# A change to a kernel

A Trainium2 kernel in raw Bass. Each change is traced through the code before it is run; then its result is given, and at the end why.

## The inputs

From the reference program:

~~~python
kernel_name = 'mk_vit_tower_cls_d1_tok_img1024_r4_d1f42b'
~~~

The reference program's inputs, by name, type and shape:

~~~text
x: float32 [64, 3, 96, 96]
cls_tok: float32 [1, 1, 256]
L0_tok_W: float32 [768, 256]
L0_tok_b: float32 [256]
L0_tok_cls_token: float32 [1, 1, 256]
L0_tok_pos_embedding: float32 [1, 37, 256]
L0_tok_gamma: float32 [256]
L0_tok_beta: float32 [256]
L0_attn_norm_scale: float32 [256]
L0_attn_norm_bias: float32 [256]
L0_attn_in_proj_w: float32 [256, 1184]
L0_attn_A_log: float32 [16]
L0_attn_dt_bias: float32 [16]
L0_attn_bcB_scale: float32 [64]
L0_attn_bcC_scale: float32 [64]
L0_attn_B_bias: float32 [64]
L0_attn_C_bias: float32 [64]
L0_attn_theta_w: float32 [256, 32]
L0_attn_D: float32 [16]
L0_attn_out_proj_w: float32 [512, 256]
L0_ffn_gate_w: float32 [8, 256]
L0_ffn_gate_up_proj: float32 [8, 2048, 256]
L0_ffn_down_proj: float32 [8, 256, 1024]
~~~

## The kernel

This version passes the check below. Parts that the changes do not touch are left out, as marked.

~~~python
import concourse.bass as bass
from concourse import mybir
from concourse.alu_op_type import AluOpType as ALU
from contextlib import ExitStack
import numpy as np
BATCH, CH, IMG, PATCH = 64, 3, 96, 16
E = 256
HP = IMG // PATCH
NP = HP * HP
D = CH * PATCH * PATCH
L = NP + 2
G3 = 3
R = G3 * L
NT = -(-BATCH // G3)
LAST = (BATCH - G3 * (NT - 1)) * L
TOK = BATCH * L
INNER, STATE, HEADS = 512, 64, 16
HD = INNER // HEADS
HALF = STATE // 2
SMALL = 2 * STATE + 2 * HEADS + HALF
PROJ = 2 * INNER + 2 * STATE + 2 * HEADS
DC, KC, YC = D // 128, E // 128, INNER // 128
NE, FF = 8, 1024
FC = FF // 128
HFF = FF // 2
ST = TOK * 2 // 128 + NE - 1
RECW = E + NE
CW = E
ACC = TOK + 128
WEXP = KC * 2 * FF + FC * E
SLOTS = 3
PIECES = 2 * NT
PIECE = -(-NE * WEXP // PIECES)
OFF_GU, OFF_DN = 0, KC * 2 * FF
PRODUCTS = [(0, 0), (0, 1), (1, 0)]
f32, i32, f32r = mybir.dt.float32, mybir.dt.int32, mybir.dt.float32r
ACT = mybir.ActivationFunctionType
AX = mybir.AxisListType
TWO_PI = 2.0 * np.pi
MAGIC = 1.5 * 2.0 ** 23
PI_HI = float(np.float32(6.28125))
PI_MD = float(np.float32(TWO_PI - 6.28125))
PI_LO = float(TWO_PI - 6.28125 - np.float32(TWO_PI - 6.28125))
PI_IN = 3.1415925
CONST = {}
def constants():
    k = np.arange(128)
    kk, ss = np.meshgrid(k, k, indexing="ij")
    same = (kk // L == ss // L) & (kk < R) & (ss < R)
    parts = [
        ("ident", np.eye(128)),
        ("causal", same & (kk < ss)),
        ("upto", same & (kk <= ss)),
        ("after", same & (kk > ss)),
        ("shift", same & (kk == ss + 1)),
# ... lines 56 to 75 left out
    ]
    at = 0
    for name, a in parts:
        CONST[name] = (at, at + a.shape[1])
        at += a.shape[1]
    return np.concatenate([np.asarray(a, np.float32) for _, a in parts], 1)
CONSTS = constants()
def program(nc, patches, base_a, base_b, gammas, betas, w_tok, w_in, w_theta, norm_cols, head_rows,
            bc_rows, w_out, w_gate, w_experts, consts, out):
    rec = nc.dram_tensor("records", (ACC, RECW), f32, kind="Internal").ap()
    acc = nc.dram_tensor("accumulator", (ACC, E), f32, kind="Internal").ap()
    parts = [nc.dram_tensor("weights_" + n, (128, PIECES * PIECE), f32, kind="Internal").ap() for n in ("high", "low")]
    with ExitStack() as top:
        def sb(ctx, name, shape, dt=f32):
            return ctx.enter_context(nc.sbuf_tensor(name, shape, dt))
        def sems(names):
            return {n: top.enter_context(nc.semaphore(n)) for n in names.split()}
        ps = top.enter_context(nc.psum_tensor("ps", [128, 8, 512], f32))
# ... lines 94 to 100 left out
            a, b = CONST[name]
            return cst[0:rows, a:b]
        with ExitStack() as mid:
            keep = dict(
                xz=sb(mid, "xz", [128, NT, 2 * INNER]),
                rot=sb(mid, "rot", [128, NT, 2, STATE]), loga=sb(mid, "loga", [128, NT, HEADS]),
                coef=sb(mid, "coef", [128, NT, HEADS]), diag=sb(mid, "diag", [128, NT, HEADS]))
            cut = dict(sems("whole_in0 whole_in1 high_ok low_ok high_out0 high_out1 low_out0 low_out1"),
                       whole=sb(mid, "whole_piece", [128, 2, PIECE]), high=sb(mid, "high_piece", [128, 2, PIECE], f32r))
            with ExitStack() as first:
                small = sb(first, "small", [128, NT, SMALL])
                with ExitStack() as ctx:
                    embed_and_project(nc, ctx, sb, sems, ps, cst, c, keep, small, cut, parts, w_experts, rec, acc, patches,
                                      base_a, base_b, gammas, betas, w_tok, w_in, w_theta, norm_cols, bc_rows, consts)
                with ExitStack() as ctx:
                    scan_coefficients(nc, ctx, sb, sems, ps, c, keep, small, head_rows)
            with ExitStack() as ctx:
                mix_tokens(nc, ctx, sb, sems, ps, c, keep, cut, parts, w_experts, rec, logits, acc, w_out, w_gate)
        with ExitStack() as ctx:
            wts = sb(ctx, "wts", [128, SLOTS, 2 * WEXP], f32r)
            wload = sems("wdma w_ready")
            with ExitStack() as inner:
                route(nc, inner, sb, sems, ps, c, logits, slot_row, tab, upto_e, onehot, rec, wts, wload, parts)
            experts(nc, ctx, sb, sems, ps, c, slot_row, tab, upto_e, onehot, rec, acc, wts, wload, parts, out)
def lag(eng, sem, i, n):
    if not isinstance(i, int) or i >= n:
        eng.wait_ge(sem, i - n + 1)
def settle(eng, sem):
    eng.sem_inc(sem, 1)
def row(t, i, rows=R):
    return t[0:rows, bass.ds(i, 1), :].rearrange("p o n -> p (o n)")
def live(i):
    return not isinstance(i, int) or 0 <= i < NT
def steps(eng, step, ahead, behind):
    lo = (behind + 3) // 2 * 2
    hi = (NT - ahead) // 2 * 2
    for n in range(-ahead, lo):
        step(n, n % 2)
    pairs(eng, step, lo, hi)
    for n in range(hi, NT + behind):
        step(n, n % 2)
def pairs(eng, step, first, last):
    assert (last - first) % 2 == 0 and first % 2 == 0
    with eng.Fori(first // 2, last // 2) as j:
        step(2 * j, 0)
        step(2 * j + 1, 1)
def load_piece(sp, cut, w_experts, p, b):
    if not isinstance(p, int) or p >= 2:
        sp.wait_ge(cut[f"low_out{b}"], 8 * (p - b))
    sp.dma_start(cut["whole"][:, b, :], w_experts[:, bass.ds(p * PIECE, PIECE)]).then_inc(cut[f"whole_in{b}"], 16)
def store_piece(sp, cut, parts, p, b):
    sp.wait_ge(cut["high_ok"], p + 1)
    sp.dma_start(parts[0][:, bass.ds(p * PIECE, PIECE)], cut["high"][:, b, :].bitcast(f32)).then_inc(cut[f"high_out{b}"], 16)
    sp.wait_ge(cut["low_ok"], p + 1)
    sp.dma_start(parts[1][:, bass.ds(p * PIECE, PIECE)], cut["whole"][:, b, :]).then_inc(cut[f"low_out{b}"], 16)
def high_of_piece(nc, act, cut, p, b):
    act.wait_ge(cut[f"whole_in{b}"], 8 * (p + 2 - b))
    if not isinstance(p, int) or p >= 2:
        act.wait_ge(cut[f"high_out{b}"], 8 * (p - b))
    nc.scalar.activation(cut["high"][:, b, :], cut["whole"][:, b, :], ACT.Copy).then_inc(cut["high_ok"], 1)
def low_of_piece(nc, dve, cut, p, b):
    dve.wait_ge(cut["high_ok"], p + 1)
    nc.vector.tensor_tensor(cut["whole"][:, b, :], cut["whole"][:, b, :], cut["high"][:, b, :].bitcast(f32),
                            ALU.subtract).then_inc(cut["low_ok"], 1)
def embed_and_project(nc, ctx, sb, sems, ps, cst, c, keep, small, cut, parts, w_experts, rec, acc, patches,
                      base_a, base_b, gammas, betas, w_tok, w_in, w_theta, norm_cols, bc_rows, consts):
# ... lines 167 to 189 left out
    empty = sb(ctx, "empty", [128, RECW])
    s = sems("passed_a wload tokload base_ok patch0 patch1 embedded pre_ok st1 mv1_ok var1_ok mean1_ok rs1_ok m1 n1 n2 "
             "hid_ok st2 mv2_ok var2_ok rcp_ok var3_ok rs2_ok u_ok ux_ok xt_ps xt_ok proj_ok silu_ok small_ok bcw_ok "
             "ms_ok rms_ok bn0 bn_ok hu_ok hu_out0 hu_out1 empty0 empty_out")
    patch, hu_out = [s["patch0"], s["patch1"]], [s["hu_out0"], s["hu_out1"]]
    tok = [ps[0:R, b, 0:E] for b in range(2)]
    tps = [ps[:, 2 + b, 0:4 * R].rearrange("p (a r) -> p a r", a=4) for b in range(2)]
    XP, ZP, SP_ = ps[0:R, 4, :], ps[0:R, 5, :], ps[0:R, 6, 0:SMALL]
    with nc.Block() as block:
        @block.sync
        def _(sp):
            sp.dma_start(pin[:, 0, :], patches[0]).then_inc(patch[0], 16)
            sp.dma_start(wt[:], w_tok).then_inc(s["tokload"], 16)
            sp.dma_start(pin[:, 1, :], patches[1]).then_inc(patch[1], 16)
            for dst, src in ((base[0:R, :], base_a), (pre[0:R, :], base_b), (cst[:], consts), (gam[0:R, :], gammas),
                             (bet[0:R, :], betas), (ncol[:], norm_cols), (wi[:], w_in), (wth[:], w_theta),
                             (bcr[0:R], bc_rows)):
                sp.dma_start(dst, src).then_inc(s["wload"], 16)
            def store_hu(i, b):
                sp.wait_ge(s["hu_ok"], i + 1)
                rows = LAST if isinstance(i, int) and i == NT - 1 else R
                sp.dma_start(acc[bass.ds(i * R, rows), :], hu[0:rows, b, :]).then_inc(hu_out[b], 16)
            def step(n, b):
                if live(n + 4) and not (isinstance(n, int) and n + 4 < 2):
                    sp.wait_ge(s["embedded"], n + 3)
                    sp.dma_start(pin[:, b, :], patches[bass.ds(n + 4, 1)].rearrange("o p n -> p (o n)")).then_inc(patch[b], 16)
                if live(n + 1):
                    load_piece(sp, cut, w_experts, n + 1, 1 - b)
                    store_hu(n + 1, 1 - b)
                if live(n):
                    store_piece(sp, cut, parts, n, b)
            steps(sp, step, 4, 0)
            sp.wait_ge(s["empty0"], 1)
            sp.dma_start(rec[TOK:ACC, :], empty[:]).then_inc(s["empty_out"], 16)
            sp.dma_start(acc[TOK:ACC, :], empty[:, 0:E]).then_inc(s["empty_out"], 16)
            sp.wait_ge(s["empty_out"], 32)
            for o in hu_out:
                sp.wait_ge(o, 16 * (NT // 2))
        @block.tensor
        def _(pe):
            ident = c("ident", 128)[0:R, 0:R]
            def embed(i, b):
                pe.wait_ge(patch[b], 8 * (i + 2 - b))
                lag(pe, s["pre_ok"], i, 2)
                for k in range(DC):
                    last = nc.tensor.matmul(tok[b], pin[:, b, k * R:(k + 1) * R], wt[:, k, :],
                                            start=(k == 0), stop=(k == DC - 1))
                last.then_inc(s["embedded"], 1)
            def turn(i, b):
                pe.wait_ge(s["ux_ok"], i + 1)
                lag(pe, s["xt_ok"], i, 2)
                for a in range(4):
                    last = nc.tensor.transpose(tps[b][:, a, :], ux[0:R, b, a // 2, (a % 2) * 128:(a % 2) * 128 + 128], ident)
                last.then_inc(s["xt_ps"], 1)
            def step(n, b):
                if live(n + 2):
                    embed(n + 2, b)
                if live(n + 1):
                    turn(n + 1, 1 - b)
                if live(n):
                    pe.wait_ge(s["xt_ok"], n + 1)
                    lag(pe, s["silu_ok"], n, 1)
                    lag(pe, s["small_ok"], n, 1)
                    if isinstance(n, int) and n == 0:
                        pe.wait_ge(s["wload"], 16 * 9)
                    for k in range(KC):
                        x = xt[:, b, 2 + k, :]
                        first, end = k == 0, k == KC - 1
                        nc.tensor.matmul(XP, x, wi[:, k, 0:INNER], start=first, stop=end)
                        nc.tensor.matmul(ZP, x, wi[:, k, INNER:2 * INNER], start=first, stop=end)
                        nc.tensor.matmul(SP_[:, 0:SMALL - HALF], x, wi[:, k, 2 * INNER:], start=first, stop=end)
                    for k in range(KC):
                        last = nc.tensor.matmul(SP_[:, SMALL - HALF:], xt[:, b, k, :], wth[:, k, :], start=(k == 0),
                                                stop=(k == KC - 1))
                    last.then_inc(s["proj_ok"], 1)
            pe.wait_ge(s["tokload"], 16)
            steps(pe, step, 2, 0)
        @block.vector
        def _(dve):
            v = nc.vector
            v.memset(empty[:], 0.0).then_inc(s["empty0"], 1)
            dve.wait_ge(s["wload"], 16 * 9)
            v.tensor_tensor(base[0:R, :], base[0:R, :], pre[0:R, :], ALU.add).then_inc(s["base_ok"], 1)
            dve.wait_ge(s["base_ok"], 1)
# ... lines 274 to 327 left out
                v.tensor_copy(row(small, i)[:, 2 * STATE:], SP_[:, 2 * STATE:]).then_inc(s["small_ok"], 1)
                dve.wait_ge(s["bcw_ok"], i + 1)
                for a in range(2):
                    last = v.tensor_tensor_reduce(out=junk[0:R, a, :], in0=bcw[0:R, a, :], in1=bcw[0:R, a, :], scale=1.0 / STATE,
                                                  scalar=1e-6, op0=ALU.mult, op1=ALU.add, accum_out=ms[0:R, a:a + 1])
                last.then_inc(s["ms_ok"], 1)
            def norm_small(i, b):
                if not live(i):
                    return
                dve.wait_ge(s["rms_ok"], i + 1)
                for a in range(2):
                    last = v.scalar_tensor_tensor(out=bcw[0:R, a, :], in0=bcw[0:R, a, :], scalar=ms[0:R, a:a + 1],
                                                  in1=bcr[0:R, a, :], op0=ALU.mult, op1=ALU.mult)
                last.then_inc(s["bn0"], 1)
                dve.wait_ge(s["bn0"], i + 1)
                v.tensor_tensor(row(small, i)[:, 0:2 * STATE], bcw[0:R].rearrange("p a n -> p (a n)"),
                                bcr[0:R, 2:4, :].rearrange("p a n -> p (a n)"), ALU.add).then_inc(s["bn_ok"], 1)
            def step(n, b):
                take_small(n - 1, 1 - b)
                statistics(n + 2, b)
                norm_small(n - 1, 1 - b)
                tokenizer_norm(n + 2, b)
                if live(n):
                    low_of_piece(nc, dve, cut, n, b)
                mixer_norms(n + 2, b)
            steps(dve, step, 2, 1)
        @block.gpsimd
        def _(pool):
            g = nc.gpsimd
            half = c("neghalf")
            pool.wait_ge(s["wload"], 16 * 9)
            def step(n, b):
                if live(n - 1):
                    pool.wait_ge(s["ms_ok"], n)
                    g.tensor_tensor(ms[0:R, :], ms[0:R, :], half.to_broadcast([R, 2]), ALU.pow).then_inc(s["rms_ok"], 1)
                if live(n + 2):
                    i = n + 2
                    r1, r2 = rs1[0:R, b:b + 1], rs2[0:R, b, :]
                    pool.wait_ge(s["var1_ok"], i + 1)
                    g.tensor_tensor(r1, r1, half, ALU.pow).then_inc(s["rs1_ok"], 1)
                    pool.wait_ge(s["var3_ok"], i + 1)
                    g.tensor_tensor(r2, r2, half.to_broadcast([R, 2]), ALU.pow).then_inc(s["rs2_ok"], 1)
                    pool.wait_ge(s["ux_ok"], i + 1)
                    if not isinstance(i, int) or i >= 2:
                        pool.wait_ge(hu_out[b], 8 * (i - b))
                    g.tensor_tensor(hu[0:R, b, :], hid[0:R, b, :], ux[0:R, b, 0, :], ALU.add).then_inc(s["hu_ok"], 1)
            steps(pool, step, 2, 1)
        @block.scalar
        def _(act):
            a = nc.scalar
            def step(n, b):
                if live(n + 1):
                    i, q = n + 1, 1 - b
                    act.wait_ge(s["xt_ps"], i + 1)
                    lag(act, s["proj_ok"], i, 2)
                    a.activation(xt[:, q, 0:2, :], tps[q][:, 0:2, :], ACT.Copy)
                    for k in range(KC):
                        last = a.activation(xt[:, q, 2 + k, :], tps[q][:, 2 + k, :], ACT.Identity, scale=ncol[:, 0, k:k + 1],
                                            bias=ncol[:, 1, k:k + 1])
                    last.then_inc(s["xt_ok"], 1)
                if live(n):
                    act.wait_ge(s["proj_ok"], n + 1)
                    a.activation(row(keep["xz"], n)[:, 0:INNER], XP, ACT.Silu)
                    a.activation(row(keep["xz"], n)[:, INNER:], ZP, ACT.Silu).then_inc(s["silu_ok"], 1)
                    high_of_piece(nc, act, cut, n, b)
            act.wait_ge(s["wload"], 16 * 9)
            steps(act, step, 1, 0)
def scan_coefficients(nc, ctx, sb, sems, ps, c, keep, small, head_rows):
    NH = NT * HEADS
    NA = NT * 2 * HALF
    hr = sb(ctx, "hr", [128, 3, HEADS])
    ea = sb(ctx, "ea", [128, HEADS])
    dtv = sb(ctx, "dtv", [128, NT, HEADS])
    ab = sb(ctx, "ab", [128, NT, HEADS])
    el = sb(ctx, "el", [128, NT, HEADS])
    cn = sb(ctx, "cn", [128, NT, HEADS])
    cx = sb(ctx, "cx", [128, NT, HEADS])
    dm = sb(ctx, "dm", [128, NT])
    th = sb(ctx, "th", [128, NT, HALF])
    ang = sb(ctx, "ang", [128, NT, 2, HALF])
    kf = sb(ctx, "kf", [128, NT, 2, HALF])
    ra = sb(ctx, "ra", [128, NT, HALF])
    rb = sb(ctx, "rb", [128, NT, HALF])
    rc = sb(ctx, "rc", [128, NT, HALF])
    rd = sb(ctx, "rd", [128, NT, HALF])
    bc = sb(ctx, "bc", [128, NT, STATE])
    gtt = sb(ctx, "gtt", [128, NT])
    s = sems("hload dchain abs_in abs_ok soft_ok sig_ok ea_ok cx_ok theta_ok phi_ok shift_ok ang_ok sin_ok pchain rotc_ok")
    phi = [ps[0:R, q, 0:NT // 2 * HALF].rearrange("p (t n) -> p t n", n=HALF) for q in range(2)]
    sh = ps[0:R, 2, 0:NH].rearrange("p (t n) -> p t n", n=HEADS)
    HT = NT // 2
# ... lines 419 to 422 left out
    with nc.Block() as block:
        @block.sync
        def _(sp):
            sp.dma_start(hr[0:R], head_rows).then_inc(s["hload"], 16)
        @block.scalar
        def _(act):
            a = nc.scalar
            act.wait_ge(s["hload"], 16)
            a.activation(r(ea), hr[0:R, 0, :], ACT.Exp).then_inc(s["ea_ok"], 1)
            a.activation(r(el), small[0:R, :, 2 * STATE + HEADS:2 * STATE + 2 * HEADS], ACT.Exp, scale=-1.0).then_inc(s["sig_ok"], 1)
            act.wait_ge(s["abs_in"], 1)
            a.activation(r(ab), r(dtv), ACT.Abs).then_inc(s["abs_ok"], 1)
            act.wait_ge(s["abs_ok"], 1)
            a.activation(r(ab), r(ab), ACT.Exp, scale=-1.0).then_inc(s["abs_ok"], 1)
            act.wait_ge(s["abs_ok"], 2)
            a.activation(r(ab), r(ab), ACT.Ln, bias=1.0).then_inc(s["soft_ok"], 1)
            act.wait_ge(s["ang_ok"], 1)
            a.activation(r(ang), r(ang), ACT.Sin).then_inc(s["sin_ok"], 1)
        @block.tensor
        def _(pe):
            pe.wait_ge(s["theta_ok"], 1)
            for q in range(2):
                last = nc.tensor.matmul(phi[q], c("upto")[:, 0:R], th[0:R, q * HT:(q + 1) * HT, :], start=True, stop=True)
            last.then_inc(s["phi_ok"], 1)
            pe.wait_ge(s["cx_ok"], 1)
            nc.tensor.matmul(sh, c("shift")[:, 0:R], r(cx), start=True, stop=True).then_inc(s["shift_ok"], 1)
        @block.vector
        def _(dve):
            v = nc.vector
            n = [0]
            def link(ins):
                n[0] += 1
                ins.then_inc(s["dchain"], 1)
                dve.wait_ge(s["dchain"], n[0])
            dve.wait_ge(s["hload"], 16)
            v.tensor_tensor(r(dtv), small[0:R, :, 2 * STATE:2 * STATE + HEADS], over_tiles(hr[0:R, 1, :], HEADS), ALU.add).then_inc(s["abs_in"], 1)
            dve.wait_ge(s["sig_ok"], 1)
            link(v.tensor_scalar_add(r(el), r(el), 1.0))
            link(v.reciprocal(r(el), r(el)))
            dve.wait_ge(s["soft_ok"], 1)
            link(v.scalar_tensor_tensor(out=r(dtv), in0=r(dtv), scalar=0.0, in1=r(ab), op0=ALU.max, op1=ALU.add))
            link(v.reduce_sum(r(dm), r(dtv), AX.X))
            link(v.tensor_scalar(r(dm), r(dm), 1.0 / HEADS, None, ALU.mult))
            v.tensor_tensor(r(th), small[0:R, :, SMALL - HALF:SMALL], dm[0:R, :, None].to_broadcast([R, NT, HALF]), ALU.mult).then_inc(s["theta_ok"], 1)
            link(v.tensor_tensor(r(cn), r(dtv), r(el), ALU.mult))
            link(v.tensor_scalar(r(el), r(el), -1.0, 1.0, ALU.mult, ALU.add))
            v.tensor_tensor(r(cx), r(dtv), r(el), ALU.mult).then_inc(s["cx_ok"], 1)
            dve.wait_ge(s["ea_ok"], 1)
            link(v.tensor_tensor(r(keep["loga"]), r(dtv), over_tiles(r(ea), HEADS), ALU.mult))
            link(v.tensor_scalar(r(keep["loga"]), r(keep["loga"]), -1.0, None, ALU.mult))
            dve.wait_ge(s["phi_ok"], 1)
            for q in range(2):
                v.tensor_scalar_add(ang[0:R, q * HT:(q + 1) * HT, 0, :], phi[q], float(np.pi / 2))
                last = v.tensor_copy(ang[0:R, q * HT:(q + 1) * HT, 1, :], phi[q])
            link(last)
            link(v.tensor_scalar(r(kf), r(ang), 1.0 / TWO_PI, MAGIC, ALU.mult, ALU.add))
            link(v.tensor_scalar(r(kf), r(kf), MAGIC, None, ALU.subtract))
            for part in (PI_HI, PI_MD, PI_LO):
                link(v.scalar_tensor_tensor(out=ang[0:R].rearrange("p t a n -> p (t a n)"),
                                            in0=kf[0:R].rearrange("p t a n -> p (t a n)"), scalar=-part,
                                            in1=ang[0:R].rearrange("p t a n -> p (t a n)"), op0=ALU.mult, op1=ALU.add))
            v.tensor_scalar(r(ang), r(ang), PI_IN, -PI_IN, ALU.min, ALU.max).then_inc(s["ang_ok"], 1)
            dve.wait_ge(s["shift_ok"], 1)
            link(v.tensor_tensor(r(keep["coef"]), r(cn), sh, ALU.add))
            dve.wait_ge(s["sin_ok"], 1)
            re, im = small[0:R, :, 0:HALF], small[0:R, :, HALF:STATE]
            co, si = ang[0:R, :, 0, :], ang[0:R, :, 1, :]
            v.tensor_tensor(r(ra), re, co, ALU.mult)
            link(v.tensor_tensor(r(rb), im, si, ALU.mult))
            v.tensor_tensor(keep["rot"][0:R, :, 0, 0:HALF], r(ra), r(rb), ALU.subtract)
            v.tensor_tensor(r(kf)[:, :, 0, :], re, si, ALU.mult)
            link(v.tensor_tensor(r(kf)[:, :, 1, :], im, co, ALU.mult))
            link(v.tensor_tensor(keep["rot"][0:R, :, 0, HALF:STATE], r(kf)[:, :, 0, :], r(kf)[:, :, 1, :], ALU.add))
            dve.wait_ge(s["rotc_ok"], 1)
            link(v.tensor_tensor(r(bc), keep["rot"][0:R, :, 0, :], keep["rot"][0:R, :, 1, :], ALU.mult))
            link(v.reduce_sum(r(gtt), r(bc), AX.X))
            link(v.tensor_tensor(r(keep["diag"]), r(cn), gtt[0:R, :, None].to_broadcast([R, NT, HEADS]), ALU.mult))
            link(v.tensor_tensor(r(keep["diag"]), r(keep["diag"]), over_tiles(hr[0:R, 2, :], HEADS), ALU.add))
        @block.gpsimd
        def _(pool):
            g = nc.gpsimd
            pool.wait_ge(s["sin_ok"], 1)
            re, im = small[0:R, :, STATE:STATE + HALF], small[0:R, :, STATE + HALF:2 * STATE]
            co, si = ang[0:R, :, 0, :], ang[0:R, :, 1, :]
            g.tensor_tensor(r(rc), re, co, ALU.mult)
            g.tensor_tensor(r(rd), im, si, ALU.mult).then_inc(s["pchain"], 1)
            pool.wait_ge(s["pchain"], 1)
            g.tensor_tensor(keep["rot"][0:R, :, 1, 0:HALF], r(rc), r(rd), ALU.subtract).then_inc(s["pchain"], 1)
            pool.wait_ge(s["pchain"], 2)
            g.tensor_tensor(r(rc), re, si, ALU.mult)
            g.tensor_tensor(r(rd), im, co, ALU.mult).then_inc(s["pchain"], 1)
            pool.wait_ge(s["pchain"], 3)
            g.tensor_tensor(keep["rot"][0:R, :, 1, HALF:STATE], r(rc), r(rd), ALU.add).then_inc(s["rotc_ok"], 1)
def mix_tokens(nc, ctx, sb, sems, ps, c, keep, cut, parts, w_experts, rec, logits, acc, w_out, w_gate):
# ... lines 517 to 534 left out
    rs = sb(ctx, "rs3", [128, 1])
    s = sems("passed_b w2load rot_ok bct_ps bct_ok g_ok gm_ok la_ok d_ok dec_ok wm_ok xc_ok xq_ok y_ok y1_ok yg_ok yt_ps yt_ok o_ok "
             "h1_ok st3_ok mv3_ok var4_ok rs3_ok xn_ok xnt_ps xnt_ok l_ok lg_ok h1_out0 h1_out1 xn_out0 xn_out1 hu_in0 hu_in1")
    YP = ps[0:R, 0, :]
    DP = ps[0:R, 1:3, 0:HEADS * L // 2]
    BP = ps[0:STATE, 3, 0:2 * R].rearrange("p (a r) -> p a r", a=2)
    GP, LP = ps[0:R, 4, 0:R], ps[0:R, 4, 128:128 + NE]
    TP = ps[:, 5, 0:YC * R].rearrange("p (a r) -> p a r", a=YC)
    OP = ps[0:R, 6, 0:E]
    XP = ps[:, 7, 0:KC * R].rearrange("p (a r) -> p a r", a=KC)
    h1_out, xn_out = [s["h1_out0"], s["h1_out1"]], [s["xn_out0"], s["xn_out1"]]
    hu_in = [s["hu_in0"], s["hu_in1"]]
    AHEAD, BEHIND = 3, 3
    with nc.Block() as block:
        @block.sync
        def _(sp):
            sp.dma_start(wo[:], w_out).then_inc(s["w2load"], 16)
            sp.dma_start(wg[:], w_gate).then_inc(s["w2load"], 16)
            def load_hu(i, b):
                lag(sp, s["h1_ok"], i, 2)
                rows = LAST if isinstance(i, int) and i == NT - 1 else R
                sp.dma_start(hu[0:rows, b, :], acc[bass.ds(i * R, rows), :]).then_inc(hu_in[b], 16)
            def store(i, b):
                rows = LAST if isinstance(i, int) and i == NT - 1 else R
                sp.wait_ge(s["h1_ok"], i + 1)
                sp.dma_start(acc[bass.ds(i * R, rows), :], h1[0:rows, b, :]).then_inc(h1_out[b], 16)
                sp.wait_ge(s["xn_ok"], i + 1)
                sp.dma_start(rec[bass.ds(i * R, rows), 0:E], xn[0:rows, b, :]).then_inc(xn_out[b], 16)
            def step(n, b):
                if live(n):
                    load_hu(n, b)
                if live(n + 1):
                    load_piece(sp, cut, w_experts, NT + n + 1, 1 - b)
                if live(n):
                    store_piece(sp, cut, parts, NT + n, b)
                if live(n - 2):
                    store(n - 2, b)
            steps(sp, step, 1, 2)
            for o in h1_out + xn_out:
                sp.wait_ge(o, 16 * (NT // 2))
            for o in ("high_out0", "high_out1", "low_out0", "low_out1"):
                sp.wait_ge(cut[o], 16 * NT)
        @block.tensor
        def _(pe):
            ident = c("ident", 128)[0:R, 0:R]
            def turn_bc(i, b):
                pe.wait_ge(s["rot_ok"], i + 1)
                lag(pe, s["bct_ok"], i, 1)
                settle(pe, s["passed_b"])
                for q in range(2):
                    last = nc.tensor.transpose(BP[:, q, :], rotb[0:R, b, q, :], ident)
                last.then_inc(s["bct_ps"], 1)
            def decays(i, b):
                pe.wait_ge(s["la_ok"], i + 1)
                lag(pe, s["dec_ok"], i, 1)
                for q in range(2):
                    last = nc.tensor.matmul(DP[:, q, :], c("after")[:, 0:R],
                                            la[0:R, q * 8:(q + 1) * 8, :].rearrange("p h l -> p (h l)"), start=True, stop=True)
# ... lines 593 to 637 left out
            def step(n, b):
                if live(n + 2):
                    turn_bc(n + 2, b)
                    decays(n + 2, b)
                scan_and_out_proj(n, b)
                if live(n - 3):
                    turn_x(n - 3, 1 - b)
                if live(n - 1):
                    turn_y(n - 1, 1 - b)
                if live(n + 2):
                    scores(n + 2, b)
                if live(n - 3):
                    gate(n - 3, 1 - b)
            pe.wait_ge(s["w2load"], 32)
            steps(pe, step, AHEAD, BEHIND)
        @block.scalar
        def _(act):
            a = nc.scalar
            def step(n, b):
                if live(n + 2):
                    i = n + 2
                    act.wait_ge(s["bct_ps"], i + 1)
                    lag(act, s["g_ok"], i, 2)
                    a.activation(bct[:, b, :, :], BP, ACT.Copy).then_inc(s["bct_ok"], 1)
                    act.wait_ge(s["d_ok"], i + 1)
                    lag(act, s["wm_ok"], i, 2)
                    a.activation(dec[0:R, b].rearrange("p (q h) l -> p q (h l)", q=2), DP, ACT.Exp).then_inc(s["dec_ok"], 1)
                if live(n - 3):
                    act.wait_ge(s["xnt_ps"], n - 2)
                    lag(act, s["l_ok"], n - 3, 1)
                    a.activation(xnt[:], XP, ACT.Copy).then_inc(s["xnt_ok"], 1)
                if live(n - 1):
                    act.wait_ge(s["yt_ps"], n)
                    lag(act, s["o_ok"], n - 1, 1)
                    a.activation(yt[:], TP, ACT.Copy).then_inc(s["yt_ok"], 1)
                if live(n):
                    high_of_piece(nc, act, cut, NT + n, b)
            steps(act, step, AHEAD, BEHIND)
        @block.vector
        def _(dve):
            v = nc.vector
            def weights(i, b):
                dve.wait_ge(s["g_ok"], i + 1)
                lag(dve, s["wm_ok"], i, 2)
                v.tensor_tensor(gm[0:R, b, :], GP, c("causal")[:, 0:R], ALU.mult).then_inc(s["gm_ok"], 1)
                dve.wait_ge(s["gm_ok"], i + 1)
                dve.wait_ge(s["dec_ok"], i + 1)
                lag(dve, s["y_ok"], i, 2)
                v.tensor_tensor(wm[0:R, b, :].rearrange("p (h g l) -> p h g l", h=HEADS, g=G3),
                                dec[0:R, b, :, None, :].to_broadcast([R, HEADS, G3, L]),
                                gm[0:R, b, None, :].rearrange("p o (g l) -> p o g l", g=G3).to_broadcast([R, HEADS, G3, L]),
                                ALU.mult).then_inc(s["wm_ok"], 1)
            def gated(i, b):
                dve.wait_ge(s["y_ok"], i + 1)
                dve.wait_ge(s["xq_ok"], i + 1)
                lag(dve, s["yt_ps"], i, 2)
                v.tensor_tensor(yg[0:R, b, :], YP, xq[0:R, b, :], ALU.add).then_inc(s["y1_ok"], 1)
                dve.wait_ge(s["y1_ok"], i + 1)
                v.tensor_tensor(yg[0:R, b, :], yg[0:R, b, :], row(keep["xz"], i)[:, INNER:], ALU.mult).then_inc(s["yg_ok"], 1)
            def low_part(i, b):
                low_of_piece(nc, dve, cut, NT + i, b)
            def residual(i, b):
                dve.wait_ge(s["o_ok"], i + 1)
                dve.wait_ge(hu_in[b], 8 * (i + 2 - b))
                lag(dve, s["xn_ok"], i, 1)
                if not isinstance(i, int) or i >= 2:
                    dve.wait_ge(h1_out[b], 8 * (i - b))
                v.tensor_tensor(h1[0:R, b, :], OP, hu[0:R, b, :], ALU.add).then_inc(s["h1_ok"], 1)
# ... lines 706 to 715 left out
            def expert_norm(i, b):
                dve.wait_ge(s["rs3_ok"], i + 1)
                lag(dve, s["xnt_ps"], i, 2)
                if not isinstance(i, int) or i >= 2:
                    dve.wait_ge(xn_out[b], 8 * (i - b))
                v.tensor_scalar(xn[0:R, b, :], h1[0:R, b, :], mv[0:R, 0:1], rs[0:R, :], ALU.subtract, ALU.mult).then_inc(s["xn_ok"], 1)
            def step(n, b):
                for stage, i, q in ((weights, n + 1, 1 - b), (low_part, n, b), (residual, n - 2, b), (gated, n, b),
                                    (take_logits, n - 3, 1 - b), (expert_norm, n - 2, b)):
                    if live(i):
                        stage(i, q)
            steps(dve, step, AHEAD, BEHIND)
        @block.gpsimd
        def _(pool):
            g = nc.gpsimd
            def heads(ap):
                return ap.rearrange("p (h d) -> p h d", h=HEADS)
            def step(n, b):
                if live(n + 3):
                    i, q = n + 3, 1 - b
                    lag(pool, s["bct_ps"], i, 2)
                    g.tensor_copy(rotb[0:R, q].rearrange("p a n -> p (a n)"),
                                  row(keep["rot"][:].rearrange("p t a n -> p t (a n)"), i)).then_inc(s["rot_ok"], 1)
                    lag(pool, s["d_ok"], i, 1)
                    g.tensor_tensor(la[0:R], row(keep["loga"], i)[:, :, None].to_broadcast([R, HEADS, L]),
                                    c("step")[:, None, :].to_broadcast([R, HEADS, L]), ALU.mult).then_inc(s["la_ok"], 1)
                if live(n + 1):
                    i, q = n + 1, 1 - b
                    lag(pool, s["y_ok"], i, 2)
                    g.tensor_tensor(heads(xc[0:R, q, :]), heads(row(keep["xz"], i)[:, 0:INNER]),
                                    row(keep["coef"], i)[:, :, None].to_broadcast([R, HEADS, HD]), ALU.mult).then_inc(s["xc_ok"], 1)
                    lag(pool, s["y1_ok"], i, 2)
                    g.tensor_tensor(heads(xq[0:R, q, :]), heads(row(keep["xz"], i)[:, 0:INNER]),
                                    row(keep["diag"], i)[:, :, None].to_broadcast([R, HEADS, HD]), ALU.mult).then_inc(s["xq_ok"], 1)
                if live(n - 2):
                    pool.wait_ge(s["var4_ok"], n - 1)
                    g.tensor_tensor(rs[0:R, :], rs[0:R, :], c("neghalf"), ALU.pow).then_inc(s["rs3_ok"], 1)
            steps(pool, step, AHEAD, BEHIND)
def load_expert(sp, wts, wload, parts, e):
    for k in range(2):
        sp.dma_start(wts[:, e % SLOTS, k * WEXP:(k + 1) * WEXP].bitcast(f32),
                     parts[k][:, e * WEXP:(e + 1) * WEXP]).then_inc(wload["wdma"], 16)
def route(nc, ctx, sb, sems, ps, c, logits, slot_row, tab, upto_e, onehot, rec, wts, wload, parts):
    mx = sb(ctx, "mx", [128, NT])
    pr = sb(ctx, "pr", [128, NT, NE])
    gt = sb(ctx, "gt", [128, NT, NE, NE])
    eq = sb(ctx, "eq", [128, NT, NE, NE])
    rank = sb(ctx, "rank", [128, NT, NE])
    comb = sb(ctx, "comb", [128, NT, NE])
    sel = sb(ctx, "sel", [128, NT, NE])
    tot = sb(ctx, "tot", [128, NE, NT])
    run_ = sb(ctx, "run_", [128, NE, NT])
    cmp_ = sb(ctx, "cmp_", [128, NE, TOK // 128])
    te = sb(ctx, "te", [128, NE])
    ti = sb(ctx, "ti", [128, NE])
    own = sb(ctx, "own", [128, NT, NE])
    whole = sb(ctx, "whole", [128, NT, NE])
    pk = sb(ctx, "pk", [128, NT, NE])
    lo = sb(ctx, "lo", [128, NT, 2])
    hi = sb(ctx, "hi", [128, NT, 2])
    spare = wts[:, SLOTS - 1, :].bitcast(f32)
    A, B = NT * 2 * 128, NT * 2 * (128 + ST)
    in_tile = spare[:, 0:A].rearrange("p (t k n) -> p t k n", t=NT, k=2)
# ... lines 779 to 781 left out
    et = sb(ctx, "et", [128, ST, NE - 1])
    ef = sb(ctx, "ef", [128, 2, ST])
    s = sems("ls_ok ex_ok comb_ok sel_ok cnt_ok rchain lo_ok place_ok slot_ok comb_out")
    WP = ps[0:R, 0, 0:NT * NE].rearrange("p (t e) -> p t e", e=NE)
    TPS = ps[:, 1, 0:NT * NE].rearrange("p (t e) -> p e t", e=NE)
    SLOT = ps[:, 2, 0:ST]
    PARTS = 2
    TH = NT // PARTS
    def r(t):
        return t[0:R]
    with nc.Block() as block:
        @block.sync
        def _(sp):
            for e in range(SLOTS - 1):
                load_expert(sp, wts, wload, parts, e)
                if e == 0:
                    sp.wait_ge(s["comb_ok"], 1)
                    sp.dma_start(rec[0:(NT - 1) * R, CW:RECW].rearrange("(t p) w -> p t w", p=R),
                                 comb[0:R, 0:NT - 1, :]).then_inc(s["comb_out"], 16)
                    sp.dma_start(rec[(NT - 1) * R:TOK, CW:RECW], comb[0:LAST, NT - 1, :]).then_inc(s["comb_out"], 16)
                sp.wait_ge(wload["wdma"], 32 * (e + 1))
                sp.sem_inc(wload["w_ready"], 1)
            sp.wait_ge(s["comb_out"], 32)
        @block.scalar
        def _(act):
            act.wait_ge(s["ls_ok"], 1)
            nc.scalar.activation(r(pr), r(pr), ACT.Exp).then_inc(s["ex_ok"], 1)
        @block.tensor
        def _(pe):
            pe.wait_ge(s["sel_ok"], 1)
            flat = sel[0:R].rearrange("p t e -> p (t e)")
            nc.tensor.matmul(ps[0:R, 0, 0:NT * NE], c("before")[:, 0:R], flat, start=True, stop=True)
            nc.tensor.matmul(ps[:, 1, 0:NT * NE], c("ones"), flat, start=True, stop=True).then_inc(s["cnt_ok"], 1)
            for h in range(PARTS):
                pe.wait_ge(s["place_ok"], h + 1)
                for t in range(h * TH, (h + 1) * TH):
                    for k in range(2):
                        last = nc.tensor.matmul(SLOT, in_tile[0:R, t, k, :], of_tile[0:R, t, k, :],
                                                start=(t == 0 and k == 0), stop=(t == NT - 1 and k == 1))
            last.then_inc(s["slot_ok"], 1)
        @block.vector
        def _(dve):
# ... lines 824 to 884 left out
            link(v.tensor_copy(ef[:, 1, :], ef[:, 0, :]))
            for first in range(SLOTS, NE, SLOTS):
                link(v.tensor_scalar(fold[:], ef[:, 0, :], float(first), -float(SLOTS), ALU.is_ge, ALU.mult))
                link(v.tensor_tensor(ef[:, 1, :], ef[:, 1, :], fold[:], ALU.add))
            v.tensor_copy(tab[:], ef[:])
# ... lines 890 to 895 left out
def experts(nc, ctx, sb, sems, ps, c, slot_row, tab, upto_e, onehot, rec, acc, wts, wload, parts, out):
# ... lines 897 to 905 left out
    give = sb(ctx, "give", [128, 2], i32)
    s = sems("passed_c take_ok rec0 rec1 xt4_ps xhigh_ok xt4_ok gu_ok sg_ok hh_ok ht_ps hhigh_ok ht_ok dn_ok wj_ok ws_ok ys_ok add0 add1 copied")
    recd, added = [s["rec0"], s["rec1"]], [s["add0"], s["add1"]]
    GUP = [[ps[:, 2 * q, :], ps[:, 2 * q + 1, :]] for q in range(2)]
    HT = [ps[:, 4 + q, :].rearrange("p (a r) -> p a r", a=4) for q in range(2)]
    YP = ps[:, 6, 0:E]
    XP = ps[:, 7, 0:KC * 128].rearrange("p (a r) -> p a r", a=KC)
    def each_tile(eng, step):
        step(0, 0, False, True)
        step(1, 1, True, True)
        pairs(eng, lambda i, b: step(i, b, True, True), 2, ST - 3)
        step(ST - 3, 0, True, True)
        step(ST - 2, 1, True, True)
        step(ST - 1, 0, True, False)
    def add_done(eng, t, b):
        if not isinstance(t, int) or t >= 2:
            eng.wait_ge(added[b], 8 * (t - b))
    with nc.Block() as block:
        @block.sync
        def _(sp):
            for e in range(SLOTS - 1, NE):
                if e >= SLOTS:
                    tiles = sp.value_load(upto_e[0:1, e - SLOTS:e - SLOTS + 1], min_val=0, max_val=ST)
                    sp.wait_ge(s["dn_ok"], 2 * tiles + 1)
                load_expert(sp, wts, wload, parts, e)
                sp.wait_ge(wload["wdma"], 32 * (e + 1))
                sp.sem_inc(wload["w_ready"], 1)
            for q in range(2):
                sp.wait_ge(added[q], 16 * ((ST + 1 - q) // 2))
            sp.dma_start(out.rearrange("b l e -> (b l) e"), acc[0:TOK, :]).then_inc(s["copied"], 16)
            sp.wait_ge(s["copied"], 16)
        @block.gpsimd
        def _(pool):
            def record(t, b):
                pool.wait_ge(s["take_ok"], t + 1)
                settle(pool, s["passed_c"])
                nc.gpsimd.indirect_dma_start(
                    out=xr[:, b, :], out_offset=None, in_=rec,
                    in_offset=bass.IndirectOffsetOnAxis(ap=take[:, b:b + 1], axis=0)).then_inc(recd[b], 16)
            def step(i, b, before, more):
                if not isinstance(i, int) or i < ST - 2:
                    pool.wait_ge(s["ws_ok"], i + 1)
                    pool.wait_ge(s["xt4_ps"], i + 1)
                    record(i + 2, b)
                if before:
                    scatter(i - 1, 1 - b)
            def scatter(t, b):
                pool.wait_ge(s["ys_ok"], t + 1)
                if not isinstance(t, int) or t >= 1:
                    pool.wait_ge(added[1 - b], 8 * t if b == 0 else 8 * (t + 1))
                settle(pool, s["passed_c"])
                nc.gpsimd.indirect_dma_start(
                    out=acc, out_offset=bass.IndirectOffsetOnAxis(ap=give[:, b:b + 1], axis=0),
                    in_=ys[:, b, :], in_offset=None, compute_op=ALU.add).then_inc(added[b], 16)
            record(0, 0)
            record(1, 1)
            each_tile(pool, step)
            scatter(ST - 1, 0)
        @block.tensor
        def _(pe):
# ... lines 966 to 972 left out
            def gate_up(i, b, q, place):
                if q == 0:
                    pe.wait_ge(s["xt4_ok"], i + 1)
                if not isinstance(i, int) or i >= 1:
                    pe.wait_ge(s["hh_ok"], 2 * i + q - 1)
                for k in range(KC):
                    for x, w in PRODUCTS:
                        for u in range(2):
                            at = w * WEXP + OFF_GU + k * 2 * FF + u * FF + q * HFF
                            last = nc.tensor.matmul(GUP[q][u], xt[:, b, x, k, :], row(wts, place, 128)[:, at:at + HFF],
                                                    start=(k == 0 and (x, w) == PRODUCTS[0]),
                                                    stop=(k == KC - 1 and (x, w) == PRODUCTS[-1]))
                last.then_inc(s["gu_ok"], 1)
            def turn(i, q):
                pe.wait_ge(s["hh_ok"], 2 * i + q + 1)
                if not isinstance(i, int) or i >= 1:
                    pe.wait_ge(s["ht_ok"], 2 * i + q - 1)
                for a in range(4):
                    last = nc.tensor.transpose(HT[q][:, a, :], hh[:, q, a * 128:(a + 1) * 128], ident)
                last.then_inc(s["ht_ps"], 1)
            def down(i, q, place):
# ... lines 994 to 996 left out
                for a in range(4):
                    for x, w in PRODUCTS:
                        at = w * WEXP + OFF_DN + (4 * q + a) * E
                        last = nc.tensor.matmul(YP, ht[:, q, x, a, :], row(wts, place, 128)[:, at:at + E],
                                                start=(q == 0 and a == 0 and (x, w) == PRODUCTS[0]),
                                                stop=(q == 1 and a == 3 and (x, w) == PRODUCTS[-1]))
                last.then_inc(s["dn_ok"], 1)
            def place_of(t):
                return pe.value_load(tab[0:1, 1, bass.ds(t, 1)], min_val=0, max_val=SLOTS - 1)
            def step(i, b, before, more):
                place = place_of(i)
                expert = pe.value_load(tab[0:1, 0, bass.ds(i, 1)], min_val=0, max_val=NE - 1)
                pe.wait_ge(wload["w_ready"], expert + 1)
                gate_up(i, b, 0, place)
                if before:
                    last_place = place_of(i - 1)
                    turn(i - 1, 1)
                    down(i - 1, 0, last_place)
                gate_up(i, b, 1, place)
                if more:
                    features(i + 1, 1 - b)
                turn(i, 0)
                if before:
                    down(i - 1, 1, last_place)
            pe.sem_inc(s["dn_ok"], 1)
            features(0, 0)
            each_tile(pe, step)
            turn(ST - 1, 1)
            last_place = place_of(ST - 1)
            down(ST - 1, 0, last_place)
            down(ST - 1, 1, last_place)
        @block.scalar
        def _(act):
            a = nc.scalar
            def gate(i, q):
                act.wait_ge(s["gu_ok"], 2 * i + q + 1)
                if not isinstance(i, int) or i >= 1:
                    act.wait_ge(s["hh_ok"], 2 * i + q - 1)
                a.activation(sg[:, q, :], GUP[q][0], ACT.Silu).then_inc(s["sg_ok"], 1)
            def turned(i, q):
                act.wait_ge(s["ht_ps"], 2 * i + q + 1)
                if not isinstance(i, int) or i >= 1:
                    act.wait_ge(s["dn_ok"], 2 * i + q)
                a.activation(ht[:, q, 0], HT[q], ACT.Copy).then_inc(s["hhigh_ok"], 1)
            def features(t, b):
                act.wait_ge(s["xt4_ps"], t + 1)
                if not isinstance(t, int) or t >= 2:
                    act.wait_ge(s["gu_ok"], 2 * t - 2)
                a.activation(xt[:, b, 0], XP, ACT.Copy).then_inc(s["xhigh_ok"], 1)
            def step(i, b, before, more):
                gate(i, 0)
                if before:
                    turned(i - 1, 1)
                gate(i, 1)
                if more:
                    features(i + 1, 1 - b)
                turned(i, 0)
            features(0, 0)
            each_tile(act, step)
            turned(ST - 1, 1)
        @block.vector
        def _(dve):
            v = nc.vector
            def features(t, b):
                dve.wait_ge(s["xhigh_ok"], t + 1)
                v.tensor_tensor(xt[:, b, 1], XP, xt[:, b, 0].bitcast(f32), ALU.subtract).then_inc(s["xt4_ok"], 1)
            def turned(i, q):
                dve.wait_ge(s["hhigh_ok"], 2 * i + q + 1)
                v.tensor_tensor(ht[:, q, 1], HT[q], ht[:, q, 0].bitcast(f32), ALU.subtract).then_inc(s["ht_ok"], 1)
            def gated(i, q):
                dve.wait_ge(s["sg_ok"], 2 * i + q + 1)
                if not isinstance(i, int) or i >= 1:
                    dve.wait_ge(s["ht_ps"], 2 * i + q - 1)
                v.tensor_tensor(hh[:, q, :], sg[:, q, :], GUP[q][1], ALU.mult).then_inc(s["hh_ok"], 1)
            def weights(t, b):
                dve.wait_ge(recd[b], 8 * (t + 2 - b))
                add_done(dve, t, b)
                v.tensor_tensor(wj[:], xr[:, b, CW:CW + NE], row(onehot, t, 128), ALU.mult).then_inc(s["wj_ok"], 1)
                dve.wait_ge(s["wj_ok"], t + 1)
                v.reduce_sum(ws[:, b:b + 1], wj[:], AX.X)
                v.tensor_copy(give[:, b:b + 1], slot_row[:, bass.ds(t, 1)]).then_inc(s["ws_ok"], 1)
            def result(t, b):
                dve.wait_ge(s["dn_ok"], 2 * t + 3)
                dve.wait_ge(s["ws_ok"], t + 1)
                v.tensor_scalar(ys[:, b, :], YP, ws[:, b:b + 1], None, ALU.mult).then_inc(s["ys_ok"], 1)
            def taking(t, b):
                if not isinstance(t, int) or t >= 2:
                    dve.wait_ge(recd[b], 8 * (t - b))
                v.tensor_copy(take[:, b:b + 1], slot_row[:, bass.ds(t, 1)]).then_inc(s["take_ok"], 1)
            def step(i, b, before, more):
                gated(i, 0)
                if before:
                    turned(i - 1, 1)
                weights(i, b)
                if not isinstance(i, int) or i < ST - 2:
                    taking(i + 2, b)
                gated(i, 1)
                if more:
                    features(i + 1, 1 - b)
                turned(i, 0)
                if before:
                    result(i - 1, 1 - b)
            taking(0, 0)
            taking(1, 1)
            features(0, 0)
            each_tile(dve, step)
            turned(ST - 1, 1)
            result(ST - 1, 0)
def kernel(x, cls_tok, L0_tok_W, L0_tok_b, L0_tok_cls_token, L0_tok_pos_embedding, L0_tok_gamma, L0_tok_beta,
# ... lines 1106 to 1117 left out
    base_a = np.tile(np.concatenate([np.zeros_like(pos[:1]), pos], 0), (G3, 1))
    base_b = np.tile(np.concatenate([f(cls_tok)[0], f(L0_tok_cls_token)[0], np.broadcast_to(f(L0_tok_b), (NP, E))], 0), (G3, 1))
    gam = np.tile(np.concatenate([np.ones_like(pos[:1]), np.broadcast_to(f(L0_tok_gamma), (L - 1, E))], 0), (G3, 1))
    bet = np.tile(np.concatenate([np.zeros_like(pos[:1]), np.broadcast_to(f(L0_tok_beta), (L - 1, E))], 0), (G3, 1))
# ... lines 1122 to 1126 left out
    dn = f(L0_ffn_down_proj).transpose(0, 2, 1).reshape(NE, FC, 128, E).transpose(0, 2, 1, 3).reshape(NE, 128, -1)
    w_experts = np.zeros((128, PIECES * PIECE), gu.dtype)
    w_experts[:, :NE * WEXP] = np.concatenate([gu, dn], 2).transpose(1, 0, 2).reshape(128, -1)
    arrays = dict(
        patches=patches, base_a=base_a, base_b=base_b, gammas=gam, betas=bet,
# ... lines 1132 to 1135 left out
        w_out=chunks(f(L0_attn_out_proj_w)), w_gate=chunks(f(L0_ffn_gate_w).T),
        w_experts=w_experts, consts=CONSTS)
    nc = bacc.Bacc("TRN2", target_bir_lowering=False, num_devices=1)
    fed, args = {}, {}
    for name, a in arrays.items():
        fed["in_" + name] = np.ascontiguousarray(a)
        args[name] = nc.dram_tensor("in_" + name, a.shape, mybir.dt.from_np(a.dtype), kind="ExternalInput").ap()
    out = nc.dram_tensor("result", (BATCH, L, E), f32, kind="ExternalOutput").ap()
# ... lines 1144 to 1146 left out
~~~

## The check

Each version is built for the chip and then run in the instruction-level simulator with its race detector on. The run must end, and the outputs must be finite and agree with the reference within bounds. A version can fail by a data race, a semaphore race, a deadlock, NaN or inf, wrong values, a read of memory that it has not written, or a refusal by the build. The simulator fills memory that was never written with NaN and refuses most reads of bytes that still belong to an earlier tile.

## Change 1, to the kernel above

~~~diff
--- before.py
+++ after.py
@@ -28,6 +28,7 @@
 CW = E
 ACC = TOK + 128
 WEXP = KC * 2 * FF + FC * E
+TURNS = 12
 SLOTS = 3
 PIECES = 2 * NT
 PIECE = -(-NE * WEXP // PIECES)
@@ -118,7 +119,7 @@
                 mix_tokens(nc, ctx, sb, sems, ps, c, keep, cut, parts, w_experts, rec, logits, acc, w_out, w_gate)
         with ExitStack() as ctx:
             wts = sb(ctx, "wts", [128, SLOTS, 2 * WEXP], f32r)
-            wload = sems("wdma w_ready")
+            wload = sems("wdma0 wdma1 w_ready")
             with ExitStack() as inner:
                 route(nc, inner, sb, sems, ps, c, logits, slot_row, tab, upto_e, onehot, rec, wts, wload, parts)
             experts(nc, ctx, sb, sems, ps, c, slot_row, tab, upto_e, onehot, rec, acc, wts, wload, parts, out)
@@ -210,11 +211,12 @@
                 rows = LAST if isinstance(i, int) and i == NT - 1 else R
                 sp.dma_start(acc[bass.ds(i * R, rows), :], hu[0:rows, b, :]).then_inc(hu_out[b], 16)
             def step(n, b):
+                if live(n + 1):
+                    load_piece(sp, cut, w_experts, n + 1, 1 - b)
                 if live(n + 4) and not (isinstance(n, int) and n + 4 < 2):
                     sp.wait_ge(s["embedded"], n + 3)
                     sp.dma_start(pin[:, b, :], patches[bass.ds(n + 4, 1)].rearrange("o p n -> p (o n)")).then_inc(patch[b], 16)
                 if live(n + 1):
-                    load_piece(sp, cut, w_experts, n + 1, 1 - b)
                     store_hu(n + 1, 1 - b)
                 if live(n):
                     store_piece(sp, cut, parts, n, b)
@@ -345,10 +347,10 @@
             def step(n, b):
                 take_small(n - 1, 1 - b)
                 statistics(n + 2, b)
+                if live(n):
+                    low_of_piece(nc, dve, cut, n, b)
                 norm_small(n - 1, 1 - b)
                 tokenizer_norm(n + 2, b)
-                if live(n):
-                    low_of_piece(nc, dve, cut, n, b)
                 mixer_norms(n + 2, b)
             steps(dve, step, 2, 1)
         @block.gpsimd
@@ -389,7 +391,8 @@
                     act.wait_ge(s["proj_ok"], n + 1)
                     a.activation(row(keep["xz"], n)[:, 0:INNER], XP, ACT.Silu)
                     a.activation(row(keep["xz"], n)[:, INNER:], ZP, ACT.Silu).then_inc(s["silu_ok"], 1)
-                    high_of_piece(nc, act, cut, n, b)
+                if live(n + 1):
+                    high_of_piece(nc, act, cut, n + 1, 1 - b)
             act.wait_ge(s["wload"], 16 * 9)
             steps(act, step, 1, 0)
 def scan_coefficients(nc, ctx, sb, sems, ps, c, keep, small, head_rows):
@@ -561,15 +564,15 @@
                 sp.wait_ge(s["xn_ok"], i + 1)
                 sp.dma_start(rec[bass.ds(i * R, rows), 0:E], xn[0:rows, b, :]).then_inc(xn_out[b], 16)
             def step(n, b):
-                if live(n):
-                    load_hu(n, b)
                 if live(n + 1):
                     load_piece(sp, cut, w_experts, NT + n + 1, 1 - b)
+                if live(n - 1):
+                    load_hu(n - 1, 1 - b)
+                if live(n - 3):
+                    store(n - 3, 1 - b)
                 if live(n):
                     store_piece(sp, cut, parts, NT + n, b)
-                if live(n - 2):
-                    store(n - 2, b)
-            steps(sp, step, 1, 2)
+            steps(sp, step, 1, 3)
             for o in h1_out + xn_out:
                 sp.wait_ge(o, 16 * (NT // 2))
             for o in ("high_out0", "high_out1", "low_out0", "low_out1"):
@@ -670,8 +673,8 @@
                     act.wait_ge(s["yt_ps"], n)
                     lag(act, s["o_ok"], n - 1, 1)
                     a.activation(yt[:], TP, ACT.Copy).then_inc(s["yt_ok"], 1)
-                if live(n):
-                    high_of_piece(nc, act, cut, NT + n, b)
+                if live(n + 1):
+                    high_of_piece(nc, act, cut, NT + n + 1, 1 - b)
             steps(act, step, AHEAD, BEHIND)
         @block.vector
         def _(dve):
@@ -752,9 +755,16 @@
                     g.tensor_tensor(rs[0:R, :], rs[0:R, :], c("neghalf"), ALU.pow).then_inc(s["rs3_ok"], 1)
             steps(pool, step, AHEAD, BEHIND)
 def load_expert(sp, wts, wload, parts, e):
+    for turn in range(TURNS):
+        part, at = divmod(turn * 2 * WEXP // TURNS, WEXP)
+        upto = at + 2 * WEXP // TURNS
+        if turn > 1:
+            sp.wait_ge(wload[f"wdma{turn % 2}"], 8 * (e * TURNS + turn - turn % 2))
+        sp.dma_start(wts[:, e % SLOTS, part * WEXP + at:part * WEXP + upto].bitcast(f32),
+                     parts[part][:, e * WEXP + at:e * WEXP + upto]).then_inc(wload[f"wdma{turn % 2}"], 16)
     for k in range(2):
-        sp.dma_start(wts[:, e % SLOTS, k * WEXP:(k + 1) * WEXP].bitcast(f32),
-                     parts[k][:, e * WEXP:(e + 1) * WEXP]).then_inc(wload["wdma"], 16)
+        sp.wait_ge(wload[f"wdma{k}"], 8 * TURNS * (e + 1))
+    sp.sem_inc(wload["w_ready"], 1)
 def route(nc, ctx, sb, sems, ps, c, logits, slot_row, tab, upto_e, onehot, rec, wts, wload, parts):
     mx = sb(ctx, "mx", [128, NT])
     pr = sb(ctx, "pr", [128, NT, NE])
@@ -799,8 +809,6 @@
                     sp.dma_start(rec[0:(NT - 1) * R, CW:RECW].rearrange("(t p) w -> p t w", p=R),
                                  comb[0:R, 0:NT - 1, :]).then_inc(s["comb_out"], 16)
                     sp.dma_start(rec[(NT - 1) * R:TOK, CW:RECW], comb[0:LAST, NT - 1, :]).then_inc(s["comb_out"], 16)
-                sp.wait_ge(wload["wdma"], 32 * (e + 1))
-                sp.sem_inc(wload["w_ready"], 1)
             sp.wait_ge(s["comb_out"], 32)
         @block.scalar
         def _(act):
@@ -928,8 +936,6 @@
                     tiles = sp.value_load(upto_e[0:1, e - SLOTS:e - SLOTS + 1], min_val=0, max_val=ST)
                     sp.wait_ge(s["dn_ok"], 2 * tiles + 1)
                 load_expert(sp, wts, wload, parts, e)
-                sp.wait_ge(wload["wdma"], 32 * (e + 1))
-                sp.sem_inc(wload["w_ready"], 1)
             for q in range(2):
                 sp.wait_ge(added[q], 16 * ((ST + 1 - q) // 2))
             sp.dma_start(out.rearrange("b l e -> (b l) e"), acc[0:TOK, :]).then_inc(s["copied"], 16)
~~~

### Trace

1. Hunks, in order.
   - `TURNS = 12`.
   - `wload`: `wdma` becomes `wdma0 wdma1`.
   - Embed SP: `load_piece(n + 1)` moves ahead of the `pin` load.
   - Embed DVE: `low_of_piece(n)` moves ahead of `norm_small`.
   - Embed ACT: `high_of_piece` now takes piece n+1 in step n.
   - Mix SP: `load_hu(n - 1)` replaces `load_hu(n)`, `store(n - 3)` replaces `store(n - 2)`, the order changes, and `steps(sp, step, 1, 2)` becomes `steps(sp, step, 1, 3)`.
   - Mix ACT: piece NT+n+1 replaces NT+n.
   - `load_expert`: 12 paced DMAs, final waits, and the `w_ready` increment inside.
   - Route and experts SP: the outer wait and increment go.

2. Constants: L=38, R=114, NT=22, ST=45, WEXP=4096+2048=6144, PIECES=44, PIECE=1118. One semaphore is added to roughly 130, against the 256 on the core in the Trainium skill's overview, of which some are reserved.

3. `load_expert` ranges. 2·6144/12 = 1024, so turns 0–5 give part 0, at = 0..5120, and turns 6–11 give part 1. The last `upto` is 6144. Both parts are covered with no gap or straddle.

4. `load_expert` waits. For e=0, turn 2 waits `wdma0` ≥ 16 and turn 3 waits `wdma1` ≥ 8·(3−1)=16. Turn 11 waits 8·10=80, which is five loads. For e=1, turn 2 waits 8·14=112 = 96+16. For e=7 the final wait is 8·12·8=768 = 48·16. Turns 0 and 1 of each e ≥ 1 follow the previous expert's full wait on both semaphores. Could two DMAs share a count? Each has one DMA in flight per semaphore, so the partial-count hazard the Trainium skill's DMA page describes does not arise.

5. Removed waits. The `32 * (e + 1)` wait and `sem_inc(w_ready)` are replaced by two full waits and one increment inside the function, once per expert. PE's `w_ready >= expert + 1` still means landed data. For e ≥ 3 the `dn_ok` wait still precedes all 12 DMAs into the reused slot. Route loads only slots 0 and 1, while `spare` is slot 2. In route, SP now finishes expert 0 before waiting `comb_ok`; these loads need only `parts`, finished at mix's end by the `16 * NT` waits, so no cycle forms.

6. Embed, piece counts. ACT steps run n=-1..21 with hi=20. n=-1 converts piece 0 into buffer 0 (b=1, 1−b=0); n=20 converts 21; n=21 does none. The loop's n=2..19 gives pieces 3..20. The waits for piece 2 are `whole_in0` ≥ 32 and `high_out0` ≥ 16: correct.

7. Could ACT, now a step earlier, overwrite `high[b]` while DVE still subtracts from it? Piece p needs `whole_in` of p. SP issues that load only after `low_out` of p−2, whose store waited `low_ok >= p - 1`. So the subtraction of p−2 is finished: closed by `load_piece`'s wait. `store_piece` compares `high_ok >= p + 1`, and one engine increments it, so running ahead is harmless. Each `high_out`, `low_out` and `whole_in` has one DMA outstanding by the same chain.

8. Embed deadlock? ACT step n's end needs SP step n's `load_piece(n + 1)`, which needs SP step n−1 complete:
   - `embedded` ≥ n+2 (PE step n−1's embed);
   - `hu_ok` ≥ n+1 (Pool step n−2);
   - `high_ok` ≥ n (ACT step n−2);
   - `low_ok` ≥ n (DVE step n−1).

   DVE step n−1's `low_of_piece` needs ACT step n−2 and PE's early part of step n−1. PE step n−2 needs `xt_ok` and `silu_ok` from ACT step n−3 and `small_ok` from DVE step n−2. All are earlier than ACT step n's end. At the start, ACT step −1 needs piece 0, issued at SP step −1 with no `low_out` wait. No cycle in the printed lines.

9. Does a later DVE stage lean on the old position of `high_ok`? The bodies of `statistics`, `tokenizer_norm` and `mixer_norms` are partly left out. At n=-2 and −1 `live(n)` is false, so tokenizer and mixer already ran adjacent with no such wait in the passing version; same-engine chains do not rest on it. `norm_small` keeps `rms_ok`, and the moved subtraction touches only `whole` and `high`. WAR lags against PE in the hidden bodies cannot be confirmed.

10. Handover to mix. SP step −1 loads piece 22 with `low_out0` ≥ 176 = 11 stores. ACT n=-1 waits `whole_in0` ≥ 192 = 12 loads and `high_out0` ≥ 176. ACT n=20 converts piece 43. The final waits of 16·22=352 match 22 stores per buffer.

11. Mix SP ranges: lo=(3+3)//2·2=6, hi=20, last n=24. In the loop n=6..19, n−1 and n−3 stay live and below tile 21. `load_hu(21)` occurs at n=22 and `store(21)` at n=24, both concrete, so `LAST` rows apply. Buffer 1−b matches the parity of n−1 and n−3. Eleven stores per buffer match 16·11.

12. `load_hu` one step later, `store` one later: can DVE starve? DVE step n's `residual(n - 2)` needs `hu_in` of n−2, issued at SP step n−1, and `h1_out` of n−4, also SP step n−1.
    - SP step n−1 first does `load_piece`, which needs SP step n−2's store of piece NT+n−2: `low_ok` from DVE step n−2.
    - The `load_hu` lag needs `h1_ok` of tile n−4: DVE step n−2.
    - `store(n - 4)` needs `xn_ok` of n−4: DVE step n−2.
    - `store_piece(NT+n-1)`, which needs DVE step n−1, comes after both.

    Everything DVE step n needs comes from earlier DVE steps. At the tail, DVE step 23's `residual(21)` gets its tile and tile 19's store from SP step 22.

13. Buffer reuse: `hu[b]` is overwritten after `h1_ok >= i - 1`, `h1[b]` after `h1_out`, `xn[b]` after `xn_out`; all remain explicit. In DRAM, `acc` rows of tile i are read before `h1_ok` of i, which gates their rewrite.

14. Mix ACT: step n's end waits for piece NT+n+1, from SP step n, after SP step n−1, which needs DVE step n−1's `low_part` and ACT step n−2. DVE step n−1's `weights(n)` needs `dec_ok` of tile n, ACT step n−2, and `g_ok` from PE step n−2 (the `scores` body is partly left out). None needs ACT step n, so the earlier wait adds no cycle.

15. Weighing. No fault is found. The riskiest access is ACT's early write to `high[b]`, closed by `load_piece`'s `low_out` wait behind `store_piece`'s `low_ok`. The paced loads count exactly. Residual doubt rests on hidden DVE bodies. The forecast is a pass.

Verdict before the run: it passes the check (chance of passing: 90 in 100).

### Result

The version passed the check.

## Why change 1 passed

A near version failed with a semaphore race:

~~~text
SemaphoreRace: SP (I-2847) waits for semaphore $198 wdma >= 16, which can be met by SP (I-2844) (incremented it to 16) and also by SP (I-2845) (incremented it to 32): on hardware the wait may pass after either.
~~~

From that version to this one:

~~~diff
--- before.py
+++ after.py
@@ -120,5 +120,5 @@
         with ExitStack() as ctx:
             wts = sb(ctx, "wts", [128, SLOTS, 2 * WEXP], f32r)
-            wload = sems("wdma w_ready")
+            wload = sems("wdma0 wdma1 w_ready")
             with ExitStack() as inner:
                 route(nc, inner, sb, sems, ps, c, logits, slot_row, tab, upto_e, onehot, rec, wts, wload, parts)
@@ -759,8 +759,11 @@
         part, at = divmod(turn * 2 * WEXP // TURNS, WEXP)
         upto = at + 2 * WEXP // TURNS
-        if e > 0 or turn > 1:
-            sp.wait_ge(wload["wdma"], 16 * (e * TURNS + turn - 1))
+        if turn > 1:
+            sp.wait_ge(wload[f"wdma{turn % 2}"], 8 * (e * TURNS + turn - turn % 2))
         sp.dma_start(wts[:, e % SLOTS, part * WEXP + at:part * WEXP + upto].bitcast(f32),
-                     parts[part][:, e * WEXP + at:e * WEXP + upto]).then_inc(wload["wdma"], 16)
+                     parts[part][:, e * WEXP + at:e * WEXP + upto]).then_inc(wload[f"wdma{turn % 2}"], 16)
+    for k in range(2):
+        sp.wait_ge(wload[f"wdma{k}"], 8 * TURNS * (e + 1))
+    sp.sem_inc(wload["w_ready"], 1)
 def route(nc, ctx, sb, sems, ps, c, logits, slot_row, tab, upto_e, onehot, rec, wts, wload, parts):
     mx = sb(ctx, "mx", [128, NT])
@@ -807,6 +810,4 @@
                                  comb[0:R, 0:NT - 1, :]).then_inc(s["comb_out"], 16)
                     sp.dma_start(rec[(NT - 1) * R:TOK, CW:RECW], comb[0:LAST, NT - 1, :]).then_inc(s["comb_out"], 16)
-                sp.wait_ge(wload["wdma"], 16 * TURNS * (e + 1))
-                sp.sem_inc(wload["w_ready"], 1)
             sp.wait_ge(s["comb_out"], 32)
         @block.scalar
@@ -936,6 +937,4 @@
                     sp.wait_ge(s["dn_ok"], 2 * tiles + 1)
                 load_expert(sp, wts, wload, parts, e)
-                sp.wait_ge(wload["wdma"], 16 * TURNS * (e + 1))
-                sp.sem_inc(wload["w_ready"], 1)
             for q in range(2):
                 sp.wait_ge(added[q], 16 * ((ST + 1 - q) // 2))
~~~

The likeliest break is the paced loading in `load_expert`, which keeps two DMAs in flight. The near version put both on one semaphore: `sp.wait_ge(wload["wdma"], 16 * (e * TURNS + turn - 1))`. At expert 0, turn 2, that is `wdma >= 16`, with turns 0 and 1 both outstanding. The message names this wait and two increments, to 16 and to 32; those two are likely the DMAs of turns 0 and 1.

This version alternates `wdma0` and `wdma1` by `turn % 2` and waits `8 * (e * TURNS + turn - turn % 2)`. Turn 2 waits `wdma0` ≥ 16, turn 3 `wdma1` ≥ 16, turn 11 `wdma1` ≥ 80 (five loads). Each wait equals every increment issued so far on its semaphore, so only full completion meets it. Then `8 * TURNS * (e + 1)` on both, 96 for expert 0, precedes `w_ready`.

The rule comes from the message and the Trainium skill's DMA page: one semaphore per in-flight slot, because engines of a later DMA can fill an earlier DMA's count. The original kernel shared `wdma` between two DMAs but waited only for their sum, `32 * (e + 1)`. The near version's early wait only paces issue, so damage to its data on a chip is not shown; not run.

The trace in hindsight. The forecast was right. Step 4 decided it: one load in flight per semaphore, with counts 16, 16, 80, 112 and 768, all of which recount; it also named the shared-count hazard that the near version met. Steps 6, 10 and 11 recount too: pieces 0 to 43, 176 as 11 stores, 192 as 12 loads, 352 as 22 stores, last mix SP step 24. Steps 8, 12 and 14 found no cycle, and the run ended. Step 9 rested on partly left-out bodies (`statistics`, `tokenizer_norm`, `mixer_norms`) and step 14 partly on `scores`; the pass settles those doubts for the simulator, with no statement about the chip.

To carry over. When one DMA is cut into several paced ones, check that each wait equals the sum of all increments issued so far on its semaphore, leaving out only those ordered after the increments it counts; with two loads in flight and a wait for the older alone, that takes two semaphores.
